# A change to a kernel

A Trainium2 kernel in raw Bass. Each change is traced through the code before it is run; then its result is given, and at the end why.

## The inputs

From the reference program:

~~~python
kernel_name = 'mk_seq_postln_d2_jaxref_r8_4bdee6'
~~~

The reference program's inputs, by name, type and shape:

~~~text
L0_attn_x: float32 [8, 256, 256]
L0_attn_Wq: float32 [16, 128, 256]
L0_attn_Wk: float32 [16, 128, 256]
L0_attn_Wv: float32 [16, 128, 256]
L0_ffn_router_w: float32 [256, 16]
L0_ffn_router_b: float32 [16]
L0_ffn_expert_w: float32 [256, 256]
L0_ffn_expert_b: float32 [256]
L1_attn_W: float32 [512, 256]
L1_attn_b: float32 [512]
L1_ffn_rms_weight: float32 [256]
L1_ffn_router_w: float32 [256, 8]
L1_ffn_w_gate: float32 [8, 256, 128]
L1_ffn_w_up: float32 [8, 256, 128]
L1_ffn_w_down: float32 [8, 128, 256]
L1_ffn_sw_gate: float32 [256, 128]
L1_ffn_sw_up: float32 [256, 128]
L1_ffn_sw_down: float32 [128, 256]
~~~

## The kernel

This version passes the check below. Parts that the changes do not touch are left out, as marked.

~~~python
from contextlib import ExitStack
import concourse.bass as bass
from concourse import mybir
F32 = mybir.dt.float32
BF16 = mybir.dt.bfloat16
I32 = mybir.dt.int32
F32R = mybir.dt.float32r
ACT = mybir.ActivationFunctionType
ALU = mybir.AluOpType
AX = mybir.AxisListType
P = 128
NB, T, C = 8, 256, 256
TT = T // P
NT = NB * TT
HC = 128
NH, HD = 16, 8
# ... lines 17 to 34 left out
ROWS = 27
N_LATER = 6
FILL_SLOTS = (9, 10)
Q_LATE = 1
VB = 4
LAG = 3
VW = 32
NEG = -1.0e30
SCALE = float(HD) ** -0.5
# ... lines 44 to 50 stand in the diff
Q = 4
QT = NT // Q
QN = QT * P
ON_DVE = 3
BEGIN = (0, 1, 3, 5)
FIRST_EXPERT = 13
MISC = 14
def program(nc, x_in, Wq, Wk, Wv, r0_w, r0_b, e0_w, e0_b, W1, b1, rms_w, r1_w, w_gate, w_up, w_down,
            sw_gate, sw_up, sw_down, out):
    with ExitStack() as whole:
        def keep(name, shape, dt=F32):
            return whole.enter_context(nc.sbuf_tensor(name, shape, dt))
        m = Kept()
        m.x = keep("x", [P, NT, C])
        m.y0 = keep("y0", [P, NT, C])
        m.sg = keep("sg", [P, NT, E0])
        m.ident = keep("ident", [P, P])
        m.half_neg = keep("half_neg", [P, NT])
# ... lines 69 to 74 stand in the diff
        m.b1 = keep("b1s", [P, 4])
        m.rms = keep("rms", [P, 2])
        m.r1w = keep("r1w", [P, 2, E1])
        m.r1_hi = keep("r1_hi", [P, 2, E1])
        m.r1_lo = keep("r1_lo", [P, 2, E1])
        m.w_lo = keep("w_lo", [P, 3, E1 + 1, 2, FF])
        m.w_hi = keep("w_hi", [P, 3, E1 + 1, 2, FF])
# ... lines 82 to 87 stand in the diff
    pass
def attention(nc, m, x_in, Wq, Wk, Wv, r0_w, r0_b, e0_w, e0_b, W1, b1, rms_w, r1_w, w_gate, w_up, w_down,
              sw_gate, sw_up, sw_down):
    with ExitStack() as ctx:
        x, sg, ident, half_neg, y0 = m.x, m.sg, m.ident, m.half_neg, m.y0
        def sb(name, shape, dt=F32):
            return ctx.enter_context(nc.sbuf_tensor(name, shape, dt))
        def psum(name, shape, dt=F32):
            return ctx.enter_context(nc.psum_tensor(name, shape, dt))
        def sem(name):
            return ctx.enter_context(nc.semaphore(name))
        def at_least(eng, s, n):
            if n > 0:
                eng.wait_ge(s, n)
# ... lines 102 to 106 left out
        in_T = sb("in_T", [P, 2, T])
        xT = sb("xT", [P, 2, 2, T])
# ... lines 109 to 111 left out
        kT = sb("kT", [P, 2, PAIRS, T], BF16)
        qT = sb("qT", [P, 2, 2, PAIRS, T], BF16)
# ... lines 114 to 117 left out
        nmT = sb("nmT", [2 * 3 * PAIRS, T], BF16)
        probs = sb("probs", [P, 2, 6, 512])
        oT = sb("oT", [P, 2, 2, 2, T])
# ... lines 121 to 135 left out
        ld_x = [sem(f"ld_x{b}") for b in range(NB)]
# ... lines 137 to 141 left out
        a_ps, a_max = sem("a_ps"), sem("a_max")
        nm_tok, nmT_ps, nmT_sb, nm_rows = sem("nm_tok"), sem("nmT_ps"), sem("nmT_sb"), sem("nm_rows")
        b_ps, b_exp, b_cut, pv_ps, o_sb = sem("b_ps"), sem("b_exp"), sem("b_cut"), sem("pv_ps"), sem("o_sb")
        ot_ps = sem("ot_ps")
        ln_mv, ln_rs, ln_x = sem("ln_mv"), sem("ln_rs"), sem("ln_x")
        xT_ps, xT_sb = sem("xT_ps"), sem("xT_sb")
        lg_ps, lg_in, lg_sub, lg_exp, s_tok = sem("lg_ps"), sem("lg_in"), sem("lg_sub"), sem("lg_exp"), sem("s_tok")
        o_div, added, filled = sem("o_div"), sem("added"), sem("filled")
        v_fixed, q_zero = sem("v_fixed"), sem("q_zero")
# ... lines 151 to 156 stand in the diff
            return [0 <= s + ahead[n] < NB for n in range(MISC)]
        NMT, QKV0, QKV1, FILL2, FILL3, XT, LG, OT0, OT1, Y0, Y1, FILL0, FILL1, INT = range(MISC)
        ahead = {NMT: -1, QKV0: 1, QKV1: 1, FILL2: 0, FILL3: 0, XT: -3, LG: -3, OT0: -2, OT1: -2, Y0: -3, Y1: -3,
                 FILL0: 1, FILL1: 1, INT: 2}
        fills = [FILL0, FILL1, FILL2, FILL3]
        emptied = {NMT: (nmT_sb, 1, 1), OT0: (o_div, 2, 1), OT1: (o_div, 2, 2), INT: (inT_sb, 1, 1),
                   QKV0: (part_r, 2, 1), QKV1: (part_r, 2, 2), XT: (xT_sb, 1, 1),
                   LG: (lg_in, 1, 1), FILL0: (q_sb, 8, 2), FILL1: (q_sb, 8, 4),
# ... lines 165 to 177 left out
        def _(sp):
            sp.dma_start(x[:, 0:TT, :], x_in[0].rearrange("(n p) c -> p n c", p=P)).then_inc(ld_x[0], 16)
            for i, w in enumerate((Wq, Wk, Wv)):
# ... lines 181 to 183 left out
            for b in range(1, NB):
# ... lines 185 to 191 left out
            for dst, src in later:
                sp.dma_start(dst, src, allow_slow_non_contiguous=True).then_inc(ld_later, 16)
            def expert_in(e):
                if e >= 2:
                    sp.wait_ge(wlo_ok, 3 * (e - 1))
                gate, up, down = (sw_gate, sw_up, sw_down) if e == 0 else (w_gate[e - 1], w_up[e - 1], w_down[e - 1])
                sp.dma_start(w_in[:, e % 2, 0], gate.rearrange("(k p) f -> p k f", p=P)).then_inc(ld_e[e], 16)
                sp.dma_start(w_in[:, e % 2, 1], up.rearrange("(k p) f -> p k f", p=P)).then_inc(ld_e[e], 16)
                sp.dma_start(w_in[:, e % 2, 2], down.rearrange("f (k d) -> f k d", k=2)).then_inc(ld_e[e], 16)
            expert_in(0)
            for b in range(NB):
# ... lines 203 to 208 left out
            sp.wait_ge(ld_later, 16 * N_LATER)
# ... lines 210 to 212 left out
        def _(pool):
# ... lines 214 to 221 left out
            pool.affine_select(out=causal[:, :, :], in_=causal[:, :, :], compare_op=ALU.is_ge, fill=NEG, base=0,
                               pattern=[[0, 4], [-1, P]], channel_multiplier=1).then_inc(consts, 1)
            beside = vaug[:, :, :, :, HD:].rearrange("p b t h d -> p (b t h) d")
            pool.memset(beside, 0.0).then_inc(v_fixed, 1)
            pool.wait_ge(v_fixed, 1)
            pool.memset(beside[:, :, 0:1], 1.0).then_inc(v_fixed, 1)
            for par in range(2):
                other = slice(64 - 64 * par, P - 64 * par)
                pool.wait_ge(*((v_fixed, 2) if par == 0 else (q_zero, 1)))
# ... lines 231 to 236 stand in the diff
                pool.affine_select(out=m.same[:, 0, :], in_=m.same[:, 0, :], compare_op=ALU.not_equal, fill=1.0,
                                   base=-E0 * c, pattern=[[-1, E0]], channel_multiplier=1).then_inc(masks, 1)
            pool.wait_ge(masks, NB + 1)
            pool.tensor_copy(m.same[:, 1:, :], m.same[:, 0:1, :].to_broadcast([P, NB - 1, E0])).then_inc(masks, 1)
            pool.wait_ge(masks, NB + 2)
            pool.affine_select(out=m.before[:, :, :], in_=m.same[:, :, :], compare_op=ALU.is_gt, fill=0.0, base=0,
                               pattern=[[E0, NB], [0, E0]], channel_multiplier=-1).then_inc(masks, 1)
            def cut(b, u, lo, hi):
                pool.wait_ge(b_exp, 12 * b + 6 * u + hi)
                w = P if lo == 0 else T
                part = probs[:, u, lo:hi, :].rearrange("p c (h t) -> p (c h) t", t=w)[:, :, 0:P]
                pool.affine_select(out=part, in_=part, compare_op=ALU.is_ge, fill=0.0, base=0,
                                   pattern=[[0, 8], [1, P]], channel_multiplier=-1).then_inc(b_cut, 1)
            def add_attn(b):
                for t in range(TT):
                    pool.wait_ge(o_div, TT * b + t + 1)
                    xv = x[:, TT * b + t, 0:HC].rearrange("p (r a d) -> p a r d", a=2, d=HD)
                    pool.tensor_tensor(xv, xv, attn[:, t, :, :, :], ALU.add).then_inc(added, 1)
            def scales(b):
                pool.wait_ge(ln_mv, b + 1)
                at_least(pool, ln_x, TT * b)
                pool.tensor_tensor(rstd[:, :], mv[:, :, 1], half_neg[:, 0:TT], ALU.pow).then_inc(ln_rs, 1)
                pool.wait_ge(ln_rs, 2 * b + 1)
                pool.tensor_tensor(shift[:, :], mv[:, :, 0], rstd[:, :], ALU.mult).then_inc(ln_rs, 1)
            def weights_low(r):
                pool.wait_ge(whi_ok, r + 1)
                pool.tensor_tensor(weight_row(m.w_lo, r).bitcast(F32R), raw_row(r), weight_row(m.w_hi, r), ALU.subtract
                                   ).then_inc(wlo_ok, 1)
            def add_bias(b):
                pool.wait_ge(y0_sb, TT * (b + 1))
                yv = y0[:, TT * b:TT * (b + 1), :]
                pool.tensor_tensor(yv, yv, m.e0b[:, :].unsqueeze(1).to_broadcast([P, TT, C]), ALU.add
                                   ).then_inc(y0_ok, 1)
            for s in range(-2, NB + 3):
                cur, prev = 0 <= s - 1 < NB, 0 <= s - 2 < NB
                if 0 <= s - 3 < NB:
# ... lines 273 to 279 left out
                    add_attn(s - 2)
                if cur:
                    cut(s - 1, 1, 0, 2)
                for r in rows_of(s):
                    weights_low(r)
                if s == NB:
                    pool.wait_ge(r1_ok, 1)
                    pool.tensor_tensor(m.r1_lo[:, :, :].bitcast(F32R), m.r1w[:, :, :], m.r1_hi[:, :, :], ALU.subtract
# ... lines 288 to 293 stand in the diff
        N_CONST = 3
        @block.scalar
        def _(act):
            act.wait_ge(wT_ps, 1)
            act.copy(wT[:, :], misc[0][:, 0:3 * P]).then_inc(wT_sb, 1)
            def nmT_out(b):
                act.wait_ge(nmT_ps, b + 1)
                at_least(act, nm_rows, 32 * b)
                act.copy(nmT[:, :], misc[NMT % 2][:, :].bitcast(BF16)[0:48, 0:T]).then_inc(nmT_sb, 1)
            def inT_out(b):
                act.wait_ge(inT_ps, b + 1)
                act.copy(in_T[:, b % 2, :], misc[INT % 2][:, 0:T]).then_inc(inT_sb, 1)
            def qkv_out(b, t):
# ... lines 307 to 313 left out
                act.copy(vaug[:, b % VB, t, :, 0:HD],
# ... lines 315 to 317 left out
                act.copy(stacks[:, b % 2, :, t, :, 0:HD],
                         bank[:, 0:2 * P].rearrange("p (a h d) -> p a h d", a=2, d=HD)).then_inc(part_a, 1)
            def exps(b, k):
# ... lines 321 to 323 left out
                if k % 6 == 0:
                    at_least(act, pv_ps, 2 * b + u - 1)
                act.activation(probs[:, u, k % 6, :], bbank[n % 3][:, :], ACT.Exp, scale=SCALE).then_inc(b_exp, 1)
            def o_out(b, u):
                act.wait_ge(pv_ps, 2 * b + u + 1)
                if u == 0:
                    at_least(act, ot_ps, TT * (b - 1))
                act.copy(oT[:, b % 2, u, :, :], obank[:, :].rearrange("p (a t) -> p a t", a=2)).then_inc(o_sb, 1)
            def xT_out(b):
                act.wait_ge(xT_ps, b + 1)
                at_least(act, y0_ps, TT * (b - 1))
                act.copy(xT[:, b % 2, :, :],
                         misc[XT % 2][:, :].rearrange("p (k t) -> p k t", k=2)).then_inc(xT_sb, 1)
            def y0_out(b, t):
                act.wait_ge(y0_ps, TT * b + t + 1)
                act.copy(y0[:, TT * b + t, :], misc[(Y0 + t) % 2][:, 0:C]).then_inc(y0_sb, 1)
            def weights_high(r):
                if r % 3 == 0:
                    act.wait_ge(ld_e[r // 3], 48)
                act.copy(weight_row(m.w_hi, r).bitcast(F32R), raw_row(r)).then_inc(whi_ok, 1)
            def fill_out(b, f):
# ... lines 345 to 347 left out
                act.copy(kT[:, b % 2, 2 * f:2 * f + 2, :], fill_view(b, f)[:, 1]).then_inc(k_sb, 1)
            def normalise(b):
                act.wait_ge(ln_rs, 2 * b + 2)
                for t in range(TT):
                    xv = x[:, TT * b + t, :]
                    act.activation(xv, xv, ACT.Identity, bias=shift[:, t:t + 1], scale=rstd[:, t:t + 1]
# ... lines 354 to 357 left out
            for s in range(-2, NB + 3):
                def has(n):
                    return uses(s)[n]
                for k in range(12):
# ... lines 362 to 372 left out
                    if k in FILL_SLOTS and has(FILL0):
                        fill_out(s + 1, FILL_SLOTS.index(k))
                    elif k == 11 and has(INT):
                        inT_out(s + 2)
                    b, kb = (s - 2, k + 12 - LAG) if k < LAG else (s - 1, k - LAG)
                    if 0 <= b < NB:
                        exps(b, kb)
                    if k in SPLIT_SLOTS:
# ... lines 381 to 386 stand in the diff
                    if k == V1_SLOTS[1] and has(OT0):
                        o_out(s - 2, 1)
                    if k == 11 and has(NMT):
                        o_out(s - 1, 0)
                    if k == SOFT_SLOT + 1 and has(LG):
                        lg_out(s - 3)
        @block.vector
        def _(dve):
            ticks = [0]
            def tick(ins):
                ticks[0] += 1
                ins.then_inc(dve_c, 1)
                return ticks[0]
# ... lines 400 to 404 left out
            def maxima(b, k):
# ... lines 406 to 409 left out
                if k == 0:
                    at_least(dve, nm_tok, b)
# ... lines 412 to 414 left out
            def neg_max(b):
                dve.wait_ge(a_max, 12 * (b + 1))
                at_least(dve, nmT_ps, b)
                v = tick(dve.tensor_scalar(nm[:, :, :, 0, :], mx[:, :, :, :], -1.0, None, ALU.mult))
                for i in range(2):
                    dve.wait_ge(dve_c, v)
                    src = mx if i == 0 else nmr
                    v = tick(dve.scalar_tensor_tensor(
                        nmr[:, :, :, :].rearrange("p t a r -> p (t a) r"),
                        src[:, :, :, :].rearrange("p t a r -> p (t a) r"), -1.0 if i == 0 else 1.0,
                        nm[:, :, :, i, :].rearrange("p t a r -> p (t a) r"), ALU.mult, ALU.subtract))
                    dve.wait_ge(dve_c, v)
                    w = dve.tensor_copy(nm[:, :, :, i + 1, :], nmr[:, :, :, :])
                    if i == 0:
                        v = tick(w)
                    else:
                        w.then_inc(nm_tok, 1)
            def qk_rest(b, t):
                dve.wait_ge(part_a, TT * b + t + 1)
                at_least(dve, parts, TT * (b - 1) + t + 1)
                dve.tensor_tensor(rest[:, t, :].rearrange("p (a h d) -> p a h d", a=2, d=HD),
                                  misc[(QKV0 + t) % 2][:, 0:2 * P].rearrange("p (a h d) -> p a h d", a=2, d=HD),
                                  stacks[:, b % 2, :, t, :, 0:HD], ALU.subtract).then_inc(part_r, 1)
            def qk_parts(b, t):
                stack = stacks[:, b % 2]
                q, k = stack[:, 0, t, :, :], stack[:, 1, t, :, :]
                first = stack[:, :, t, :, 0:HD]
                dve.wait_ge(part_r, TT * b + t + 1)
                dve.tensor_copy(rest_b[:, t, :], rest[:, t, :]).then_inc(part_b, 1)
                dve.tensor_copy(q[:, :, HD:3 * HD].rearrange("p h (i d) -> p h i d", i=2),
                                     first[:, 0].unsqueeze(2).to_broadcast([P, NH, 2, HD]))
                dve.tensor_copy(k[:, :, 3 * HD:4 * HD], first[:, 1])
                dve.tensor_copy(k[:, :, 5 * HD:6 * HD], first[:, 1])
# ... lines 448 to 453 left out
                dve.tensor_tensor(q[:, :, 5 * HD:6 * HD], rst[:, 0], sec[:, 0], ALU.subtract)
                dve.tensor_tensor(k[:, :, 2 * HD:3 * HD], rst[:, 1], sec[:, 1], ALU.subtract).then_inc(parts, 1)
# ... lines 456 to 464 left out
            def residual(b, t):
# ... lines 466 to 468 left out
                at_least(dve, o_div, tile)
                v = tick(dve.reciprocal(rden[:, :], o[:, :, HD]))
                dve.wait_ge(dve_c, v)
                at_least(dve, added, tile - 1)
                dve.tensor_tensor(attn[:, t, :, :, :].rearrange("p a r d -> p (a r) d"), o[:, :, 0:HD],
                                  rden[:, :].unsqueeze(2).to_broadcast([P, NH, HD]), ALU.mult
                                  ).then_inc(o_div, 1)
            def statistics(b):
                for t in range(TT):
                    dve.wait_ge(added, TT * b + t + 1)
                    v = tick(dve.bn_stats(bst[:, t, :], x[:, TT * b + t, :]))
                at_least(dve, ln_x, TT * b)
                for t in range(TT):
                    dve.wait_ge(dve_c, v)
                    v = tick(dve.bn_aggr(mv[:, t, :], bst[:, t, :]))
                dve.wait_ge(dve_c, v)
                tick(dve.tensor_scalar(mv[:, :, 0], mv[:, :, 0], -1.0, None, ALU.mult))
                dve.tensor_scalar(mv[:, :, 1], mv[:, :, 1], LN_EPS, None, ALU.add).then_inc(ln_mv, 1)
            def softmax_a(b):
                dve.wait_ge(lg_ps, b + 1)
                at_least(dve, lg_exp, b)
                dve.tensor_tensor(lg[:, :, :], misc[LG % 2][:, 0:TT * E0].rearrange("p (t e) -> p t e", e=E0),
                                  rb0[:, :].unsqueeze(1).to_broadcast([P, TT, E0]), ALU.add
                                  ).then_inc(lg_in, 1)
                dve.wait_ge(lg_in, b + 1)
                v = tick(dve.tensor_reduce(lgm[:, :], lg[:, :, :], AX.X, ALU.max))
                dve.wait_ge(dve_c, v)
                dve.tensor_tensor(lg[:, :, :], lg[:, :, :], lgm[:, :].unsqueeze(2).to_broadcast([P, TT, E0]),
                                  ALU.subtract).then_inc(lg_sub, 1)
            def softmax_b(b):
                dve.wait_ge(lg_exp, b + 1)
                sv = sg[:, TT * b:TT * (b + 1), :]
                v = tick(dve.tensor_reduce(lgm[:, :], sv, AX.X, ALU.add))
                dve.wait_ge(dve_c, v)
                v = tick(dve.reciprocal(lgm[:, :], lgm[:, :]))
                dve.wait_ge(dve_c, v)
                dve.tensor_tensor(sv, sv, lgm[:, :].unsqueeze(2).to_broadcast([P, TT, E0]), ALU.mult
                                  ).then_inc(s_tok, 1)
            for s in range(-2, NB + 3):
                def has(n):
                    return uses(s)[n]
                for k in range(12):
# ... lines 511 to 518 left out
                    if 0 <= s < NB:
# ... lines 520 to 531 left out
        def _(pe):
# ... lines 533 to 538 left out
            def scores_a(b, k):
# ... lines 540 to 547 left out
                at_least(pe, a_max, n - 1)
                w = P if c < 2 else T
# ... lines 550 to 552 left out
                for j, pair in enumerate(pairs):
# ... lines 554 to 556 left out
            def scores_b(b, k):
# ... lines 558 to 562 left out
                at_least(pe, b_exp, n - 2)
                w, t0, s0 = (P, P, P) if c < 2 else (T, 0, 0)
                for j, pair in enumerate(pairs):
                    mm = pe.matmul(bank[:, j * w:(j + 1) * w], kT[:, b % 2, pair, s0:s0 + P],
                                   qT[:, b % 2, par, pair, t0:T], start=True, stop=True)
                mm.then_inc(b_ps, 1)
            def values(b, u, par):
                if par == 0:
                    pe.wait_ge(b_cut, 4 * b + 2 * u + 2)
                    at_least(pe, o_sb, 2 * b + u)
                for j in range(4):
                    h = 8 * u + 2 * j + par
                    pe.matmul(obank[32 * j:32 * j + 32, par * T:(par + 1) * T], vaug[:, b % VB, 0, h, :],
                              probs[:, u, 2 + 2 * (j // 2) + par, (j % 2) * T:(j % 2 + 1) * T],
                              start=True, stop=False)
                for j in range(4):
                    h = 8 * u + 2 * j + par
                    mm = pe.matmul(obank[32 * j:32 * j + 32, par * T + P:(par + 1) * T], vaug[:, b % VB, 1, h, :],
# ... lines 581 to 646 left out
            def y0_tile(b, t):
                free_bank(b - ahead[Y0], Y0 + t)
                if b == 0 and t == 0:
                    pe.wait_ge(ld_later, 16 * N_LATER)
# ... lines 651 to 654 left out
            for s in range(-2, NB + 3):
                def has(n):
                    return uses(s)[n]
                for k in range(12):
                    if 0 <= s < NB:
# ... lines 660 to 680 left out
                    if 0 <= b < NB:
                        scores_b(b, kb)
                    if k in V1_SLOTS and has(OT0):
                        values(s - 2, 1, k - V1_SLOTS[0])
                    if k in (10, 11) and has(NMT):
                        values(s - 1, 0, k - 10)
def rest_of_layers(nc, m, out):
    with ExitStack() as ctx:
        x, sg, ident, half_neg, y0 = m.x, m.sg, m.ident, m.half_neg, m.y0
        def sb(name, shape, dt=F32):
            return ctx.enter_context(nc.sbuf_tensor(name, shape, dt))
        def psum(name, shape, dt=F32):
            return ctx.enter_context(nc.psum_tensor(name, shape, dt))
        def sem(name):
            return ctx.enter_context(nc.semaphore(name))
        def at_least(eng, s, n):
            if n > 0:
                eng.wait_ge(s, n)
        w_hi, w_lo, r1_hi, r1_lo = m.w_hi, m.w_lo, m.r1_hi, m.r1_lo
        prob = sb("prob", [P, 2, P])
# ... lines 701 to 708 stand in the diff
        gsum = sb("gsum", [P, NT])
        w1T = sb("w1T", [P, 2, 2 * C])
        w1T_hi = sb("w1T_hi", [P, 2, 2 * C])
        w1T_lo = sb("w1T_lo", [P, 2, 2 * C])
        x2_hi = sb("x2_hi", [P, 2, 2, QN])
        x2_lo = sb("x2_lo", [P, 2, 2, QN])
        b1h = sb("b1h", [P, 2])
        hid = y0[:, :, :].rearrange("p (q n) c -> p q (n c)", q=Q).rearrange("p q (k t) -> p q k t", k=2)
        with ExitStack() as first:
            gate = first.enter_context(nc.sbuf_tensor("gate", [P, Q, 2, QN], F32))
            val = first.enter_context(nc.sbuf_tensor("val", [P, Q, 2, QN], F32))
# ... lines 720 to 733 left out
        w1 = sb("w1", [P, NT, E1])
        half = sb("half", [P, 2, QN])
        act_in = sb("act_in", [P, 2, QN])
        act_hi = sb("act_hi", [P, 2, QN])
        act_lo = sb("act_lo", [P, 2, QN])
        tr = [psum(f"tr{i}", [P, 512]) for i in range(2)]
        mm = [psum(f"mm{i}", [P, 512]) for i in range(4)]
        zb, gb, ub = mm[0:2], mm[2], mm[3]
# ... lines 742 to 747 stand in the diff
        rr_ok = sem("rr_ok")
        ln_dve = [sem(f"ln{i}_dve") for i in range(3)]
        ln_act = [sem(f"ln{i}_act") for i in range(3)]
        x2_ps, x2_sb = sem("x2_ps"), sem("x2_sb")
        z_ps, z_sb, g_ok, scanned, h_ps, h_add = (sem("z_ps"), sem("z_sb"), sem("g_ok"), sem("scanned"),
                                                  sem("h_ps"), sem("h_add"))
        sq_ok, ms_ok, xr_ok, xr_ps, hT_ok = sem("sq_ok"), sem("ms_ok"), sem("xr_ok"), sem("xr_ps"), sem("hT_ok")
        lg_ps, lg_sub, lg_exp, w_ok = sem("lg1_ps"), sem("lg1_sub"), sem("lg1_exp"), sem("w_ok")
        gu_ps, sil_ok, act_ok, dn_ps, dn_add = sem("gu_ps"), sem("sil_ok"), sem("act_ok"), sem("dn_ps"), sem("dn_add")
        dve_c, act_c = sem("dve_c2"), sem("act_c2")
        stored = sem("stored")
        x2_low, w1_low = sem("x2_low"), sem("w1_low")
# ... lines 760 to 765 stand in the diff
        for t in range(FIRST_EXPERT + Q * EX + 2):
            stages = [(t - b, q) for q, b in enumerate(BEGIN) if 0 <= t - b < STAGES]
            steps.append((t - FIRST_EXPERT, stages))
        tr_uses = []
        for _, stages in steps:
            for g, q in stages:
                if g in (TURN, HID, TURN1, ROUTE0):
                    tr_uses.append((g, q))
        tr_read = {TURN: x2_low, HID: h_add, TURN1: hlo_ok}
        block = ctx.enter_context(nc.Block())
        def tr_free(pe, g, q, i):
# ... lines 777 to 779 left out
            before = tr_uses[:k] if i == 0 else [u for u in tr_uses[:k] if u[0] != ROUTE0]
            if not before:
                return pe.wait_ge(g_sb, 1)
            pg, pq = before[-1]
# ... lines 784 to 794 left out
        def normalise(eng, i, q, tiles):
            eng.wait_ge(ln_rs[i], 2 * (q + 1))
            for n in tiles:
                n += QT * q
                if eng is nc.scalar:
                    w = nc.scalar.activation(x[:, n, :], x[:, n, :], ACT.Identity, bias=shift[:, n:n + 1],
                                             scale=rstd[:, n:n + 1])
                else:
                    w = eng.tensor_scalar(x[:, n, :], x[:, n, :], rstd[:, n:n + 1], shift[:, n:n + 1], ALU.mult,
                                          ALU.add)
# ... lines 805 to 807 left out
            eng.wait_ge(ln_act[i], (QT - ON_DVE) * (q + 1))
        @block.sync
        def _(sp):
            for q in range(Q):
                normed(sp, 2, q)
                for h in range(2):
                    sp.dma_start(out[2 * q + h].rearrange("(n p) c -> p n c", p=P),
                                 x[:, QT * q + TT * h:QT * q + TT * (h + 1), :]).then_inc(stored, 16)
# ... lines 816 to 821 stand in the diff
                                   ).then_inc(w1_low, 1)
            def scales(i, q):
                n0, n1 = QT * q, QT * (q + 1)
                pool.wait_ge(ln_mv[i], q + 1)
                if i > 0:
                    normed(pool, i - 1, q)
                pool.tensor_tensor(rstd[:, n0:n1], mv[:, n0:n1, 1], half_neg[:, 0:QT], ALU.pow
                                   ).then_inc(ln_rs[i], 1)
                pool.wait_ge(ln_rs[i], 2 * q + 1)
                pool.tensor_tensor(shift[:, n0:n1], mv[:, n0:n1, 0], rstd[:, n0:n1], ALU.mult).then_inc(ln_rs[i], 1)
            def sigmoid(q, k):
                pool.wait_ge(z_sb, 4 * q + 2 * k + 1)
                gv = gate[:, q, k, :]
                pool.tensor_scalar(gv, gv, 0.5, 0.5, ALU.mult, ALU.add).then_inc(g_ok, 1)
# ... lines 836 to 848 left out
            def expert(i, side):
                if i < Q * EX:
                    pool.wait_ge(hi_ok, i + 1)
                    at_least(pool, dn_ps, 2 * (i - 1))
                    for h in range(2):
                        at = slice(h * QN // 2, (h + 1) * QN // 2)
                        pool.tensor_tensor(act_lo[:, i % 2, at].bitcast(F32R), act_in[:, i % 2, at], act_hi[:, i % 2, at],
                                           ALU.subtract).then_inc(lo_ok, 1)
                if i > 0 and i % EX == 0:
                    scales(2, i // EX - 1)
                side()
# ... lines 860 to 870 stand in the diff
                    act.wait_ge(x2_ps, 2 * q + k + 1)
                    at_least(act, z_ps, 4 * (q - 1))
                    act.copy(x2_hi[:, q % 2, k, :].bitcast(F32R), tr[k][:, :]).then_inc(x2_sb, 1)
            def squash(q, k):
                act.wait_ge(z_ps, 4 * q + 2 * k + 1)
                act.activation(gate[:, q, k, :], zb[0][:, :], ACT.Tanh, bias=b1h[:, k:k + 1],
                               scale=0.5).then_inc(z_sb, 1)
                act.wait_ge(z_ps, 4 * q + 2 * k + 2)
                act.activation(val[:, q, k, :], zb[1][:, :], ACT.Tanh,
                               bias=m.b1[:, 2 + k:3 + k]).then_inc(z_sb, 1)
            def squares(q):
                normed(act, 1, q)
                for n in range(QT * q, QT * (q + 1)):
                    at_least(act, sq_ok, n)
                    act.activation(sq[:, :], x[:, n, :], ACT.Square, accum_out=ss[:, n:n + 1]).then_inc(sq_ok, 1)
            def hT_out(q):
                for k in range(2):
                    act.wait_ge(xr_ps, 2 * q + k + 1)
                    act.activation(hT_hi[:, q, k, :].bitcast(F32R), tr[k][:, :], ACT.Copy,
# ... lines 890 to 907 left out
            def expert(i, side):
                if 0 < i <= Q * EX:
                    j = i - 1
                    act.wait_ge(act_ok, j + 1)
                    at_least(act, dn_ps, 2 * (j - 1))
                    act.copy(act_hi[:, j % 2, :].bitcast(F32R), act_in[:, j % 2, :]).then_inc(hi_ok, 1)
                if i < Q * EX:
                    act.wait_ge(gu_ps, 2 * i + 1)
                    at_least(act, act_ok, i - 1)
                    act.activation(half[:, i % 2, :], gb[:, :], ACT.Tanh, scale=0.5).then_inc(sil_ok, 1)
                if i > 1 and i % EX == 1:
                    normalise(act, 2, i // EX - 1, range(ON_DVE, QT))
                side()
            follow(stage, expert)
        @block.vector
        def _(dve):
            ticks = [0]
            def tick(ins):
# ... lines 926 to 961 stand in the diff
            v = tick(dve.tensor_tensor(lim[:, 1:2], lim[:, 0:1], tot[:, 1:2], ALU.subtract))
            dve.wait_ge(dve_c, v)
            v = tick(dve.tensor_tensor(lim[:, :], lim[:, :], tot[:, 3:5], ALU.subtract))
            dve.wait_ge(dve_c, v)
            for j in range(2):
                v = tick(dve.scalar_tensor_tensor(tie[:, j, :], nth[:, j, :], lim[:, j:j + 1], tie[:, j, :],
                                                  ALU.is_le, ALU.mult))
            dve.wait_ge(dve_c, v)
            v = tick(dve.tensor_tensor(over[:, :, :], over[:, :, :], tie[:, :, :], ALU.add))
            dve.wait_ge(dve_c, v)
            dve.tensor_tensor(over[:, :, :], over[:, :, :], prob[:, :, :], ALU.mult).then_inc(chosen, 1)
            dve.wait_ge(g_ps, 1)
            dve.tensor_reduce(gsum[:, :].rearrange("p (j c) -> p j c", j=2),
                              tr[0][:, 0:2 * P].rearrange("p (j c e) -> p j c e", j=2, e=E0), AX.X, ALU.add
                              ).then_inc(g_sb, 1)
            dve.wait_ge(g_sb, 1)
            def statistics(i, q):
                n0, n1 = QT * q, QT * (q + 1)
                for n in range(n0, n1):
                    v = tick(dve.bn_stats(bst[:, n, :], x[:, n, :]))
                dve.wait_ge(dve_c, v)
                for n in range(n0, n1):
                    v = tick(dve.bn_aggr(mv[:, n, :], bst[:, n, :]))
                dve.wait_ge(dve_c, v)
                tick(dve.tensor_scalar(mv[:, n0:n1, 0], mv[:, n0:n1, 0], -1.0, None, ALU.mult))
                dve.tensor_scalar(mv[:, n0:n1, 1], mv[:, n0:n1, 1], LN_EPS, None, ALU.add).then_inc(ln_mv[i], 1)
            def add_experts(q):
                for n in range(QT * q, QT * (q + 1)):
                    v = tick(dve.scalar_tensor_tensor(x[:, n, :], y0[:, n, :], gsum[:, n:n + 1], x[:, n, :],
                                                      ALU.mult, ALU.add))
                dve.wait_ge(dve_c, v)
                statistics(0, q)
            def recur(q):
                for k in range(2):
                    dve.wait_ge(g_ok, 2 * q + k + 1)
                    dve.wait_ge(z_sb, 4 * q + 2 * k + 2)
                    for h in range(2):
                        at = slice(T * h, T * (h + 1))
                        w = dve.tensor_tensor_scan(hid[:, q, k, at], gate[:, q, k, at], val[:, q, k, at], 0.0,
                                                   ALU.mult, ALU.add)
                    w.then_inc(scanned, 1)
            def add_hidden(q):
                for i in range(2):
                    dve.wait_ge(h_ps, 2 * q + i + 1)
                    xv = x[:, QT * q + 2 * i:QT * q + 2 * i + 2, :]
                    dve.tensor_tensor(xv, xv, tr[i][:, :].rearrange("p (n c) -> p n c", n=2), ALU.add
# ... lines 1008 to 1010 left out
            def mean_square(q):
                n0, n1 = QT * q, QT * (q + 1)
                dve.wait_ge(sq_ok, n1)
                dve.tensor_scalar(ss[:, n0:n1], ss[:, n0:n1], 1.0 / C, RMS_EPS, ALU.mult, ALU.add).then_inc(ms_ok, 1)
            def over_rms(q):
                dve.wait_ge(rr_ok, q + 1)
                at_least(dve, xr_ps, 2 * q)
                for t in range(QT):
                    n = QT * q + t
                    dve.tensor_scalar(xr[:, t, :], x[:, n, :], rr[:, n:n + 1], None, ALU.mult).then_inc(xr_ok, 1)
            def h_low(q):
                for k in range(2):
                    dve.wait_ge(hT_ok, 2 * q + k + 1)
                    dve.scalar_tensor_tensor(hT_lo[:, q, k, :].bitcast(F32R), tr[k][:, :], m.rms[:, k:k + 1],
                                             hT_hi[:, q, k, :], ALU.mult, ALU.subtract).then_inc(hlo_ok, 1)
            wide = [P, QT, E1]
            def route_in(q):
                dve.wait_ge(lg_ps, q + 1)
                at_least(dve, w_ok, q)
                z = tr[0][:, 0:QT * E1].rearrange("p (n e) -> p n e", e=E1)
                v = tick(dve.tensor_reduce(red[:, :], z, AX.X, ALU.max))
                dve.wait_ge(dve_c, v)
                dve.tensor_tensor(lg1[:, :, :], z, red[:, :].unsqueeze(2).to_broadcast(wide), ALU.subtract
                                  ).then_inc(lg_sub, 1)
            def route_out(q):
                dve.wait_ge(lg_exp, q + 1)
                v = tick(dve.tensor_reduce(red[:, :], p1[:, :, :], AX.X, ALU.add))
                dve.wait_ge(dve_c, v)
                v = tick(dve.reciprocal(red[:, :], red[:, :]))
                dve.wait_ge(dve_c, v)
                v = tick(dve.tensor_tensor(p1[:, :, :], p1[:, :, :], red[:, :].unsqueeze(2).to_broadcast(wide),
                                           ALU.mult))
                dve.wait_ge(dve_c, v)
                for n in range(QT):
                    v = tick(dve.max(top[:, n, :], p1[:, n, :]))
                dve.wait_ge(dve_c, v)
                v = tick(dve.tensor_tensor(red[:, :], top[:, :, 0], top[:, :, 1], ALU.add))
                v = tick(dve.memset(top[:, :, TOP1:], -1.0))
                dve.wait_ge(dve_c, v)
                v = tick(dve.reciprocal(red[:, :], red[:, :]))
                wv = w1[:, QT * q:QT * (q + 1), :]
                for n in range(QT):
                    v = tick(dve.match_replace(out=w1[:, QT * q + n, :], in_to_replace=top[:, n, :],
                                               in_values=p1[:, n, :], imm_value=0.0))
                dve.wait_ge(dve_c, v)
                v = tick(dve.tensor_tensor(wv, p1[:, :, :], wv, ALU.subtract))
                dve.wait_ge(dve_c, v)
                dve.scalar_tensor_tensor(wv, wv, 0.5, red[:, :].unsqueeze(2).to_broadcast(wide), ALU.mult, ALU.mult
                                         ).then_inc(w_ok, 1)
            def stage(g, q):
# ... lines 1061 to 1064 left out
                elif g == TURN:
                    for k in range(2):
                        dve.wait_ge(x2_sb, 2 * q + k + 1)
                        at_least(dve, z_ps, 4 * (q - 1))
                        dve.tensor_tensor(x2_lo[:, q % 2, k, :].bitcast(F32R), tr[k][:, :], x2_hi[:, q % 2, k, :],
                                          ALU.subtract).then_inc(x2_low, 1)
# ... lines 1071 to 1086 left out
            def gated(i):
                h = half[:, i % 2, :]
                dve.wait_ge(sil_ok, i + 1)
                dve.scalar_tensor_tensor(h, h, 1.0, gb[:, :], ALU.add, ALU.mult).then_inc(mul_ok, 1)
                dve.wait_ge(gu_ps, 2 * (i + 1))
                dve.wait_ge(mul_ok, i + 1)
                at_least(dve, lo_ok, 2 * (i - 1))
                dve.tensor_tensor(act_in[:, i % 2, :], h, ub[:, :], ALU.mult
                                  ).then_inc(act_ok, 1)
            def add_down(i):
# ... lines 1097 to 1099 left out
                for t in range(QT):
# ... lines 1101 to 1107 left out
                    dve.scalar_tensor_tensor(x[:, n, :], d, share, x[:, n, :], ALU.mult, ALU.add
# ... lines 1109 to 1121 left out
        @block.tensor
        def _(pe):
            for j in range(2):
                w = pe.transpose(tr[0][:, j * P:(j + 1) * P],
                                 sg[:, NB * j:NB * (j + 1), :].rearrange("p c e -> p (c e)"), ident[:, :])
            w.then_inc(pr_ps, 1)
            for k in range(2):
                for d in range(4):
                    w = pe.transpose(mm[k][:, d * P:(d + 1) * P], m.w1_nat[:, d, k * P:(k + 1) * P], ident[:, :])
# ... lines 1131 to 1143 stand in the diff
            w.then_inc(g_ps, 1)
            pe.wait_ge(w1_low, 2)
            def x2_T(q):
                normed(pe, 0, q)
                for k in range(2):
                    tr_free(pe, TURN, q, k)
                    for t in range(QT):
                        w = pe.transpose(tr[k][:, t * P:(t + 1) * P], x[:, QT * q + t, k * P:(k + 1) * P],
                                         ident[:, :])
                    w.then_inc(x2_ps, 1)
            def three_passes(dst, a, b, first=True, last=True):
                for n, (u, v) in enumerate(((0, 0), (0, 1), (1, 0))):
                    w = pe.matmul(dst, a[u].bitcast(F32R), b[v].bitcast(F32R), start=first and n == 0,
                                  stop=last and n == 2)
                return w
            def linear(q, k):
                for j in range(2):
                    d = 2 * j + k
                    at_least(pe, z_sb, 4 * q + 2 * k + j - 1)
# ... lines 1163 to 1169 left out
            def hidden_T(q):
                pe.wait_ge(scanned, 2 * (q + 1))
                for i in range(2):
                    tr_free(pe, HID, q, i)
                    for t in range(2):
                        for k in range(2):
                            n = 2 * i + t
                            w = pe.transpose(tr[i][:, (2 * t + k) * P:(2 * t + k + 1) * P],
                                             hid[:, q, k, n * P:(n + 1) * P], ident[:, :])
                    w.then_inc(h_ps, 1)
            def h_T(q):
                pe.wait_ge(xr_ok, QT * (q + 1))
                for k in range(2):
                    tr_free(pe, TURN1, q, k)
                    for t in range(QT):
                        w = pe.transpose(tr[k][:, t * P:(t + 1) * P], xr[:, t, k * P:(k + 1) * P], ident[:, :])
                    w.then_inc(xr_ps, 1)
            def logits(q):
                pe.wait_ge(hlo_ok, 2 * (q + 1))
                tr_free(pe, ROUTE0, q, 0)
                for t in range(QT):
                    for k in range(2):
                        at = slice(t * P, (t + 1) * P)
                        w = three_passes(tr[0][:, t * E1:(t + 1) * E1], (hT_hi[:, q, k, at], hT_lo[:, q, k, at]),
# ... lines 1194 to 1206 left out
            def gate_up(i):
# ... lines 1208 to 1210 left out
                for j, (bank, free) in enumerate(((gb, mul_ok), (ub, act_ok))):
                    at_least(pe, free, i)
# ... lines 1213 to 1216 left out
            def down(i):
                e = i % EX
                pe.wait_ge(hi_ok, i + 1)
                for t in range(QT):
                    if t % 2 == 0:
                        pe.wait_ge(lo_ok, 2 * i + t // 2 + 1)
                        at_least(pe, dn_add, QT * (i - 1) + t + 2)
# ... lines 1224 to 1240 left out
def kernel(**inputs):
# ... lines 1242 to 1250 left out
    out = nc.dram_tensor("out", (NB, T, C), F32, kind="ExternalOutput").ap()
    program(nc, *args, out)
    return run_bass_kernel_spmd(nc, [arrays], core_ids=[0]).results[0]["out"]
~~~

## The check

Each version is built for the chip and then run in the instruction-level simulator with its race detector on. The run must end, and the outputs must be finite and agree with the reference within bounds. A version can fail by a data race, a semaphore race, a deadlock, NaN or inf, wrong values, a read of memory that it has not written, or a refusal by the build. The simulator fills memory that was never written with NaN and refuses most reads of bytes that still belong to an earlier tile. The race detector takes semaphore waits and drains, with what follows from them, as order. Queue order serves between TensorE's matmuls and transposes, except in the row-tile case below; on another engine it does not order a compute instruction's write after an earlier compute instruction's read, whatever the distance. It also counts as data races, when nothing orders them, two engines on one PSUM bank and 32-partition quadrant, reads included; two matmuls from different row tiles of one tiling mode into one bank and quadrant; and two Pool instructions in which different Q7 cores both read or both write the same 16 partitions, the cores being counted from each operand's start partition. A wait on an engine's compute instruction covers its earlier compute instructions. Most reads of SBUF or PSUM bytes last written under another tensor's name are refused, padding included.

## Change 1, to the kernel above

~~~diff
--- before.py
+++ after.py
@@ -44,7 +44,9 @@
 LN_EPS = 1e-5
 E0 = 16
 TOP = NB * T // E0
-BITS = 30
+BITS, LOW = 30, 14
+ROUNDS, FIRST_LOW = BITS // 2, (BITS - LOW) // 2
+N_TABLES = 6 + 2 * (ROUNDS + 1) + 4
 E1, TOP1 = 8, 2
 FF = 128
 RMS_EPS = 1e-6
@@ -69,6 +71,11 @@
         m.same = keep("same", [P, NB, E0], BF16)
         m.before = keep("before", [P, NB, E0], BF16)
         m.ones = keep("ones", [P, P])
+        m.step = keep("step", [P, ROUNDS + 1, 4])
+        m.sign = keep("sign", [P, 4])
+        m.fan = keep("fan", [P, 4])
+        m.fans = keep("fans", [P, ROUNDS + 1, 4])
+        m.first = keep("first", [P, 2, 4])
         m.e0w = keep("e0w", [P, 2, C])
         m.e0b = keep("e0b", [P, C])
         m.w1_nat = keep("w1_nat", [P, 4, C])
@@ -82,6 +89,8 @@
         attention(nc, m, x_in, Wq, Wk, Wv, r0_w, r0_b, e0_w, e0_b, W1, b1, rms_w, r1_w, w_gate, w_up, w_down,
                   sw_gate, sw_up, sw_down)
         rest_of_layers(nc, m, out)
+def quantum(r):
+    return 2.0 ** (BITS - LOW - 2 - 2 * r)
 def weight_row(weights, r):
     return weights[:, r % 3, r // 3].rearrange("p k f -> p (k f)")
 class Kept:
@@ -151,6 +160,7 @@
         dve_c, act_c, pool_c = sem("dve_c"), sem("act_c"), sem("pool_c")
         ld_later, masks = sem("ld_later"), sem("masks")
         ld_e = [sem(f"ld_e{e}") for e in range(E1 + 1)]
+        tables = sem("tables")
         y0_ps, y0_sb, y0_ok = sem("y0_ps"), sem("y0_sb"), sem("y0_ok")
         whi_ok, wlo_ok, r1_ok = sem("whi_ok"), sem("wlo_ok"), sem("r1_ok")
         def uses(s):
@@ -231,6 +241,20 @@
                 pool.memset(qT[other, :, par, :, :].bitcast(F32), 0.0).then_inc(q_zero, 1)
             pool.wait_ge(q_zero, 2)
             pool.memset(m.ones[:, :], 1.0).then_inc(pool_c, 1)
+            pool.memset(m.sign[:, 0:3], 1.0).then_inc(tables, 1)
+            pool.memset(m.sign[:, 3:4], -1.0).then_inc(tables, 1)
+            for j in range(4):
+                pool.memset(m.fan[:, j:j + 1], -3.0 if j == 3 else float(j)).then_inc(tables, 1)
+            pool.wait_ge(tables, 6)
+            for r in range(ROUNDS + 1):
+                pool.tensor_scalar(m.step[:, r, :], m.sign[:, :], quantum(r), None, ALU.mult).then_inc(tables, 1)
+                pool.tensor_scalar(m.fans[:, r, :], m.fan[:, :], quantum(r), None, ALU.mult).then_inc(tables, 1)
+            for i, unit in enumerate((1.0, 2.0 ** -LOW)):
+                pool.tensor_scalar(m.first[:, i, :], m.sign[:, :], -0.5 * unit, None, ALU.mult).then_inc(tables, 1)
+            pool.wait_ge(tables, N_TABLES - 2)
+            for i in range(2):
+                pool.tensor_tensor(m.first[:, i, :], m.first[:, i, :], m.fans[:, i * FIRST_LOW, :], ALU.add
+                                   ).then_inc(tables, 1)
             pool.memset(m.same[:, 0, :], 0.0).then_inc(masks, 1)
             for c in range(NB):
                 pool.wait_ge(masks, c + 1)
@@ -288,6 +312,7 @@
                                        ).then_inc(r1_ok, 1)
                 if 0 <= s - 3 < NB:
                     add_bias(s - 3)
+            pool.wait_ge(tables, N_TABLES)
             pool.wait_ge(y0_ok, NB)
             pool.wait_ge(wlo_ok, ROWS)
             pool.wait_ge(r1_ok, 2)
@@ -381,6 +406,7 @@
                         for r in rows_of(s)[SPLIT_SLOTS.index(k):SPLIT_SLOTS.index(k) + 1]:
                             weights_high(r)
                     if k == 9 and s == NB:
+                        act.wait_ge(ld_later, 16 * N_LATER)
                         act.copy(m.r1_hi[:, :, :].bitcast(F32R), m.r1w[:, :, :]).then_inc(r1_ok, 1)
                     if k == NORM_SLOT and has(XT):
                         normalise(s - 3)
@@ -701,8 +727,18 @@
         over = sb("over", [P, 2, P])
         tie = sb("tie", [P, 2, P])
         nth = sb("nth", [P, 2, P])
-        cand = sb("cand", [P, 1], I32)
-        flip = sb("flip", [P, 1], I32)
+        upper = sb("upper", [P, 2 * P], I32)
+        lower = sb("lower", [P, 2 * P], I32)
+        frac = sb("frac", [P, 2 * P])
+        fine = sb("fine", [P, 2 * P])
+        junk = sb("junk", [P, 2 * P], BF16)
+        above = sb("above", [P, 2 * P], BF16)
+        thr = sb("thr", [P, 2, 4])
+        pre = sb("pre", [P, 4])
+        met = sb("met", [P, 3])
+        kth = sb("kth", [P, 1])
+        cand = sb("cand", [P, 1])
+        need = sb("need", [P, 3])
         cnt = sb("cnt", [P, 3], BF16)
         lim = sb("lim", [P, 2])
         tot = sb("tot", [P, 5])
@@ -742,6 +778,8 @@
         dn = [psum(f"dn{i}", [P, 512]) for i in range(2)]
         pr_ps, pr_sb, w1_ps, w1_sb = sem("pr_ps"), sem("pr_sb"), sem("w1_ps"), sem("w1_sb")
         cand_ok, counted, totals = sem("cand_ok"), sem("counted"), sem("totals")
+        counted_a, lower_ok, frac_ok, fine_ok = sem("counted_a"), sem("lower_ok"), sem("frac_ok"), sem("fine_ok")
+        prob_ok = sem("prob_ok")
         chosen, g_ps, g_sb = sem("chosen"), sem("g_ps"), sem("g_sb")
         ln_mv = [sem(f"ln{i}_mv") for i in range(3)]
         ln_rs = [sem(f"ln{i}_rs") for i in range(3)]
@@ -760,6 +798,8 @@
         mul_ok, hi_ok, lo_ok = sem("mul_ok"), sem("hi_ok"), sem("lo_ok")
         hlo_ok = sem("hlo_ok")
         EX = E1 + 1
+        def thresholds(r):
+            return m.first[:, r // FIRST_LOW, :] if r in (0, FIRST_LOW) else thr[:, r % 2, :]
         (ADD, NORM, TURN, LIN0, LIN1, SCAN, HID, NORM1, RMS, SCALE1, TURN1, ROUTE0, ROUTE1) = range(13)
         STAGES = 13
         steps = []
@@ -816,6 +856,8 @@
             sp.wait_ge(stored, 16 * NB)
         @block.gpsimd
         def _(pool):
+            pool.wait_ge(lower_ok, 1)
+            pool.tensor_scalar(frac[:, :], lower[:, :], 2.0 ** -LOW, -0.5, ALU.mult, ALU.add).then_inc(frac_ok, 1)
             for k in range(2):
                 pool.wait_ge(w1_sb, 2 * (k + 1))
                 pool.tensor_tensor(w1T_lo[:, k, :].bitcast(F32R), w1T[:, k, :], w1T_hi[:, k, :], ALU.subtract
@@ -860,11 +902,26 @@
             follow(stage, expert)
         @block.scalar
         def _(act):
+            def count(r):
+                act.wait_ge(cand_ok, r)
+                if r == 0:
+                    act.wait_ge(pr_sb, 1)
+                if r == FIRST_LOW:
+                    act.wait_ge(fine_ok, 1)
+                values = upper if r < FIRST_LOW else fine
+                act.activation(junk[:, :], values[:, :], ACT.Sign, bias=thresholds(r)[:, 3:4],
+                               accum_out=cnt[:, 2:3]).then_inc(counted_a, 1)
+            count(0)
+            act.wait_ge(lower_ok, 1)
+            act.copy(prob[:, :, :], tr[0][:, 0:2 * P].rearrange("p (j t) -> p j t", j=2)).then_inc(prob_ok, 1)
             for k in range(2):
                 act.wait_ge(w1_ps, k + 1)
                 act.copy(w1T_hi[:, k, :].bitcast(F32R), mm[k][:, :]).then_inc(w1_sb, 1)
                 act.copy(w1T[:, k, :], mm[k][:, :]).then_inc(w1_sb, 1)
+                count(k + 1)
             act.mul(b1h[:, :], m.b1[:, 0:2], 0.5).then_inc(act_c, 1)
+            for r in range(3, ROUNDS):
+                count(r)
             act.wait_ge(act_c, 1)
             def x2_out(q):
                 for k in range(2):
@@ -926,36 +983,50 @@
                 ticks[0] += 1
                 ins.then_inc(dve_c, 1)
                 return ticks[0]
+            v = tick(dve.memset(need[:, 0:2], float(TOP)))
+            v = tick(dve.memset(need[:, 2:3], 2.0 * TOP - NB * T))
             dve.wait_ge(pr_ps, 1)
-            dve.tensor_copy(prob[:, :, :], tr[0][:, 0:2 * P].rearrange("p (j t) -> p j t", j=2)).then_inc(pr_sb, 1)
-            dve.memset(cand[:, :], 1 << (BITS - 1)).then_inc(cand_ok, 1)
+            bits = tr[0][:, 0:2 * P].bitcast(I32)
+            dve.tensor_scalar(upper[:, :], bits, LOW, None, ALU.logical_shift_right).then_inc(pr_sb, 1)
             dve.wait_ge(pr_sb, 1)
-            for r in range(BITS):
-                bit = 1 << (BITS - 1 - r)
-                dve.wait_ge(cand_ok, r + 1)
-                at_least(dve, totals, r)
-                dve.tensor_scalar(over[:, :, :].rearrange("p j t -> p (j t)"),
-                                  prob[:, :, :].rearrange("p j t -> p (j t)"), cand[:, :].bitcast(F32), None,
-                                  ALU.is_ge, ALU.add, accum_out=cnt[:, 0:1]).then_inc(counted, 1)
+            for r in range(ROUNDS):
+                now, then = thresholds(r), thr[:, (r + 1) % 2, :]
+                at_least(dve, cand_ok, r)
+                if r == FIRST_LOW:
+                    dve.wait_ge(frac_ok, 1)
+                    dve.scalar_tensor_tensor(fine[:, :], upper[:, :], thr[:, r % 2, 0:1], frac[:, :], ALU.subtract,
+                                             ALU.add).then_inc(fine_ok, 1)
+                    dve.wait_ge(fine_ok, 1)
+                values = upper if r < FIRST_LOW else fine
+                for j in range(2):
+                    w = dve.tensor_scalar(above[:, :], values[:, :], now[:, 1 + j:2 + j], None, ALU.is_ge, ALU.add,
+                                          accum_out=cnt[:, j:j + 1])
+                w.then_inc(counted, 1)
+                if r == 0:
+                    dve.tensor_scalar(lower[:, :], bits, (1 << LOW) - 1, None, ALU.bitwise_and).then_inc(lower_ok, 1)
+                v = tick(dve.scalar_tensor_tensor(pre[:, :], m.sign[:, :], now[:, 0:1], m.fans[:, r + 1, :], ALU.mult,
+                                                  ALU.add))
                 dve.wait_ge(totals, r + 1)
-                v = tick(dve.tensor_scalar(flip[:, :], tr[1][:, r % 2:r % 2 + 1], float(TOP), float(bit), ALU.is_lt,
-                                           ALU.mult))
-                dve.wait_ge(dve_c, v)
-                dve.scalar_tensor_tensor(cand[:, :], flip[:, :], bit >> 1, cand[:, :], ALU.bitwise_xor,
-                                         ALU.bitwise_xor).then_inc(cand_ok, 1)
-            dve.wait_ge(cand_ok, BITS + 1)
-            dve.tensor_scalar(over[:, :, :].rearrange("p j t -> p (j t)"),
-                              prob[:, :, :].rearrange("p j t -> p (j t)"), cand[:, :].bitcast(F32), None, ALU.is_gt,
+                v = tick(dve.scalar_tensor_tensor(met[:, :], tr[1][:, 4 * (r % 2):4 * (r % 2) + 3], 1.0, need[:, :],
+                                                  ALU.mult, ALU.is_ge, accum_out=kth[:, :]))
+                dve.wait_ge(dve_c, v)
+                dve.scalar_tensor_tensor(then, m.step[:, r, :], kth[:, :], pre[:, :], ALU.mult, ALU.add
+                                         ).then_inc(cand_ok, 1)
+            dve.wait_ge(cand_ok, ROUNDS)
+            v = tick(dve.tensor_scalar(cand[:, :], thr[:, ROUNDS % 2, 0:1], 0.5 * 2.0 ** -LOW, None, ALU.add))
+            dve.wait_ge(dve_c, v)
+            dve.wait_ge(prob_ok, 1)
+            dve.tensor_scalar(over[:, :, :].rearrange("p j t -> p (j t)"), fine[:, :], cand[:, :], None, ALU.is_gt,
                               ALU.add, accum_out=cnt[:, 0:1])
             for j in range(2):
-                w = dve.tensor_scalar(tie[:, j, :], prob[:, j, :], cand[:, :].bitcast(F32), None, ALU.is_equal,
+                w = dve.tensor_scalar(tie[:, j, :], fine[:, j * P:(j + 1) * P], cand[:, :], None, ALU.is_equal,
                                       ALU.add, accum_out=cnt[:, 1 + j:2 + j])
             w.then_inc(counted, 1)
-            dve.wait_ge(counted, BITS + 1)
+            dve.wait_ge(counted, ROUNDS + 1)
             for j in range(2):
                 v = tick(dve.tensor_tensor_scan(nth[:, j, :], m.ones[:, :], tie[:, j, :], 0.0, ALU.mult, ALU.add))
-            dve.wait_ge(totals, BITS + 1)
-            v = tick(dve.tensor_copy(tot[:, :], tr[1][:, 2:7]))
+            dve.wait_ge(totals, ROUNDS + 1)
+            v = tick(dve.tensor_copy(tot[:, :], tr[1][:, 8:13]))
             dve.wait_ge(dve_c, v)
             v = tick(dve.tensor_scalar(lim[:, 0:1], tot[:, 0:1], -1.0, float(TOP), ALU.mult, ALU.add))
             dve.wait_ge(dve_c, v)
@@ -1131,13 +1202,15 @@
                 w.then_inc(w1_ps, 1)
             same = m.same[:, :, :].rearrange("p c e -> p (c e)")
             before = m.before[:, :, :].rearrange("p c e -> p (c e)")
-            for r in range(BITS):
+            for r in range(ROUNDS):
                 pe.wait_ge(counted, r + 1)
+                pe.wait_ge(counted_a, r + 1)
                 at_least(pe, cand_ok, r)
-                pe.matmul(tr[1][:, r % 2:r % 2 + 1], same, cnt[:, 0:1], start=True, stop=True).then_inc(totals, 1)
-            pe.wait_ge(counted, BITS + 1)
-            pe.matmul(tr[1][:, 2:5], same, cnt[:, :], start=True, stop=True)
-            pe.matmul(tr[1][:, 5:7], before, cnt[:, 1:3], start=True, stop=True).then_inc(totals, 1)
+                pe.matmul(tr[1][:, 4 * (r % 2):4 * (r % 2) + 3], same, cnt[:, :], start=True, stop=True
+                          ).then_inc(totals, 1)
+            pe.wait_ge(counted, ROUNDS + 1)
+            pe.matmul(tr[1][:, 8:11], same, cnt[:, :], start=True, stop=True)
+            pe.matmul(tr[1][:, 11:13], before, cnt[:, 1:3], start=True, stop=True).then_inc(totals, 1)
             pe.wait_ge(chosen, 1)
             for j in range(2):
                 w = pe.transpose(tr[0][:, j * P:(j + 1) * P], over[:, j, :], ident[:, :])
~~~

### Trace

1. Hunks in order.
- Constants: BITS=30, LOW=14, ROUNDS=15, FIRST_LOW=8, N_TABLES=6+32+4=42.
- Kept SBUF tables: `step`, `sign`, `fan`, `fans`, `first`.
- `quantum(r)` = 2^(14-2r).
- New semaphore `tables`.
- Pool fills the tables and waits for 42 at its end.
- ACT gains a wait on `ld_later` before `r1_hi`.
- `cand` and `flip` as I32 become `upper`, `lower`, `frac`, `fine`, `junk`, `above`, `thr`, `pre`, `met`, `kth`, `cand`, `need`.
- New semaphores `counted_a`, `lower_ok`, `frac_ok`, `fine_ok`, `prob_ok`, and `thresholds(r)`.
- Pool makes `frac`; ACT counts with Sign and copies `prob`; DVE searches two bits a round; PE sums three columns into tr[1] columns 0:3 or 4:7, and the totals into 8:13.

2. `tables` arithmetic. The sign memsets give 2 and the fan memsets 4, so `wait_ge(tables, 6)` is exact. Sixteen trips of two give 38 and the two `first` scalings 40 = N_TABLES-2. The two in-place adds give 42. Only Pool increments it. The memsets of `sign` (0:3, 3:4) and of `fan` (single columns) are disjoint. Every read follows a wait, and the in-place add follows wait 40. `fans` has 16 rows, and `m.fans[:, r + 1, :]` reaches 15 at r=14.

3. Initial thresholds. `sign`=[1,1,1,-1], `fan`=[0,1,2,-3]. `first[0]` = [-0.5, 16384-0.5, 32768-0.5, 0.5-49152]. DVE uses columns 1 and 2 directly; ACT uses column 3 as a bias, so Sign sees v-(49152-0.5). The half step means an integer v never gives Sign(0). `first[1]` uses 2^-14 as unit and fans[8], quantum 0.25, so the same form holds with h=2^-15.

4. Does the ACT count agree with `need`? The accumulated sign sum is 2·count-256 per partition. Eight partitions (`same` joins one expert over c) give 2·count-2048. `need[:, 2:3]` is 2·128-2048=-1792, so count>=128 is tested. The other columns compare with 128. BF16 `cnt` holds integers to 256 exactly, signed ones too. Closed.

5. Update. `kth` sums three met flags, 0 to 3. `pre` = sign·now0 + fans[r+1]; `then` = step[r]·kth + pre = sign·(now0+kth·q)+fans[r+1]. Column 3 is -(base'+3q'), again the bias form. Round 7 has q=1, ending the 16 upper bits; r=8 starts at 0.25 and r=14 has 2^-14. A probability is at most 1.0, bits 0x3F800000, below 2^30, so 30 bits suffice.

6. Does `fine` lose bits? thr[:,0,0] after round 7 is base-0.5. For upper=base the subtraction gives 0.5, adding lower·2^-14-0.5 gives lower·2^-14 exactly. For upper above base the result is at least 1; below base it is at most -2^-14, under the threshold -2^-15. Far values may round but stay on their side. `cand` = thr[:,1,0]+2^-15 is an exact multiple of 2^-14. `is_gt` and `is_equal` therefore select as before. Thr slots: r=7 writes slot 0, r=8 reads it for `fine` and takes `first[1]` as thresholds, r=8 writes slot 1, r=14 writes slot 1, and ROUNDS%2=1. Closed.

7. Operands. `logical_shift_right` and `bitwise_and` read the PSUM bits as I32 and write I32 in SBUF, the raw-bit form. `upper` read by `is_ge` is converted to fp32, exact below 2^24 as the Trainium skill's VectorE page states. The `met` instruction has one PSUM tensor (tr[1]) and one SBUF tensor, within the limit of one PSUM input. Pool reads only SBUF. All start at partition 0. ACT Sign with a BF16 accumulator output has no printed counterpart; DVE already wrote `cnt` that way. The line that would govern a low-precision refusal is not printed.

8. Waits of the rounds, r=0. ACT `count(0)` waits for `pr_sb` 1; DVE issues two counts (`counted` 1), then `lower`, then `pre`, then waits for totals 1. PE waits counted 1 and counted_a 1, both obtainable. `need` was written before the `pr_sb` instruction, whose wait covers it. r=1: ACT must first pass `lower_ok` and `w1_ps` 1; PE issued the w1 transposes before its rounds, so `count(1)` is reached. `count(2)` follows k=1, then 3 to 14: fifteen counts. r=8: Pool's `frac` needs only `lower_ok`, so `frac_ok` arrives; ACT waits `fine_ok`. r=14: totals 15, cand_ok 15. The closing counts raise `counted` to 16, PE answers totals 16. No cycle.

9. Overwrites between rounds. A round begins behind cand_ok r, which stands behind totals r, counted r and counted_a r, so `cnt`, `junk`, `pre`, `met` and `kth` are free. `thr[(r+1)%2]` was last read in round r-1 by ACT and DVE; `wait_ge(totals, r + 1)` covers both. DVE's final write of cnt[:,2:3] follows cand_ok 15, hence ACT's last count.

10. PSUM banks. tr[0]: DVE reads for `upper`, then `lower`; ACT copies only after `lower_ok` 1, and DVE reads it next after `g_ps`. PE rewrites it after `chosen`, which follows `prob_ok`. tr[1]: the PE matmul of round r waits cand_ok r, after DVE's read. Last columns 8:11 and 11:13 are read as 8:13. Clean.

11. Is `above` a race? Within a round, j=0 and j=1 both write `above[:, :]` with no wait between. No instruction ever reads `above`, so there is no read in the pair; the accumulator outputs are different columns. The check's rule for other engines speaks of a write after an earlier read, which this is not. The passing code does wait before rewriting `sq`, also a discarded output, so a detector that wants an edge between two writes of one engine would flag this pair. The Trainium skill does not say how such a pair is judged; both writes come from one in-order queue. It stays an open risk.

12. Block boundary and rest. `m.first`, `m.step`, `m.fans` are complete by Pool's `wait_ge(tables, N_TABLES)` before the first block ends. The `ld_later` wait on ACT at s=NB concerns DMAs issued with no dependence on it. The new second-stage SBUF is about 5.1 KiB; the total cannot be formed, as allocations are left out.

13. Weighing. Values, counts and bank use all close. The riskiest new access is the double write of `above`, with no reader and on one queue. The riskiest cross-engine access, ACT's copy of `prob` from tr[0] beside DVE, is closed by `act.wait_ge(lower_ok, 1)`. The forecast is a pass, with a data race on `above` as the main alternative.

Verdict before the run: it passes the check (chance of passing: 64 in 100).

### Result

The version was refused by the build.

~~~text
ValueError: Not accumulating in float32! This might be a precision bug. Fix or silence `with nc.allow_low_precision(reason=...):`
  line 91, in program: rest_of_layers(nc, m, out)
  line 903, in rest_of_layers: @block.scalar
  line 914, in _: count(0)
  line 912, in count: act.activation(junk[:, :], values[:, :], ACT.Sign, bias=thresholds(r)[:, 3:4],
~~~

## Trying a fix

The build refuses the call to `act.activation` at line 912, reached from `count(0)` at line 914, for not accumulating in float32. The change added that call: it sums 256 Sign results per partition straight into `accum_out=cnt[:, 2:3]`, and `cnt` is BF16; its discarded output `junk` is BF16 too. Step 7 left this open. The sums are integers of magnitude at most 256, so a later conversion to BF16 loses nothing. This repair supplies an fp32 accumulator and then a BF16 copy for PE, ordered by a semaphore. Keeping `cnt` BF16 keeps the single matmul with the BF16 `same`. The two unordered writes of `above`, step 11's open risk, are separated as well.

~~~diff
--- before.py
+++ after.py
@@ -732,6 +732,6 @@
         frac = sb("frac", [P, 2 * P])
         fine = sb("fine", [P, 2 * P])
-        junk = sb("junk", [P, 2 * P], BF16)
-        above = sb("above", [P, 2 * P], BF16)
+        junk = sb("junk", [P, 2 * P])
+        signs = sb("signs", [P, 1])
         thr = sb("thr", [P, 2, 4])
         pre = sb("pre", [P, 4])
@@ -911,5 +911,7 @@
                 values = upper if r < FIRST_LOW else fine
                 act.activation(junk[:, :], values[:, :], ACT.Sign, bias=thresholds(r)[:, 3:4],
-                               accum_out=cnt[:, 2:3]).then_inc(counted_a, 1)
+                               accum_out=signs[:, :]).then_inc(counted_a, 1)
+                act.wait_ge(counted_a, 2 * r + 1)
+                act.copy(cnt[:, 2:3], signs[:, :]).then_inc(counted_a, 1)
             count(0)
             act.wait_ge(lower_ok, 1)
@@ -1000,5 +1002,6 @@
                 values = upper if r < FIRST_LOW else fine
                 for j in range(2):
-                    w = dve.tensor_scalar(above[:, :], values[:, :], now[:, 1 + j:2 + j], None, ALU.is_ge, ALU.add,
+                    w = dve.tensor_scalar((over, tie)[j][:, :, :].rearrange("p j t -> p (j t)"), values[:, :],
+                                          now[:, 1 + j:2 + j], None, ALU.is_ge, ALU.add,
                                           accum_out=cnt[:, j:j + 1])
                 w.then_inc(counted, 1)
@@ -1205,5 +1208,5 @@
             for r in range(ROUNDS):
                 pe.wait_ge(counted, r + 1)
-                pe.wait_ge(counted_a, r + 1)
+                pe.wait_ge(counted_a, 2 * (r + 1))
                 at_least(pe, cand_ok, r)
                 pe.matmul(tr[1][:, 4 * (r % 2):4 * (r % 2) + 3], same, cnt[:, :], start=True, stop=True
~~~

Accumulator and elementwise output of Sign are now fp32, and the copy waits for count 2r+1 before PE waits for 2r+2. `signs` is rewritten only behind `cand_ok`, which follows PE's matmul and so the copy. `over` and `tie` are free during the rounds and rewritten behind `cand_ok`. Space grows by a few bytes, since `above` is gone. The remaining risk is a second fault that the refusal hid, such as another build rule or the `met` accumulation. Chance of passing: 73 in 100.

The patched version passed the check.

The run confirms that the build accepts the patched version and that its values and waits pass; it was not run on a chip. The patch cures the fault for the check: the Sign sum now accumulates in fp32. It gives up BF16 in `junk` and adds a wait and a copy to each ACT count. The fp32 `junk` and the use of `over` and `tie` in place of `above` were not tested alone, so neither is proven necessary. The message names no operand, and the patch makes both `junk` and the `accum_out` target fp32, so the run does not show which of the two dtypes the build tested.

## Why change 1 failed

The deciding rule comes from the build's message: this `act.activation` call is refused for not accumulating in float32, and `nc.allow_low_precision` would silence the refusal. It applies while the program is traced, so neither the waits nor the exactness of the sums can satisfy it. Before the change, ACT did not write `cnt`. The DVE `tensor_scalar` calls that accumulate into the BF16 `cnt` were accepted then, and still are in the patched version. Their elementwise outputs, `over` and `tie`, are fp32 in both; the calls of change 1 that write the BF16 `above` stand in the vector block, after the refused call, so the run does not show whether the build would take them.

On a chip. The build refuses this version, so no program exists and nothing reaches a chip.

The trace in hindsight. Step 7 reached the right operand and then left the question open: "DVE already wrote `cnt` that way. The line that would govern a low-precision refusal is not printed." The only evidence it offered was the acceptance of a DVE `tensor_scalar`, which says nothing of an ACT `activation`, another builder. The check names a refusal by the build as a failure, and `cnt`'s BF16 and the new `accum_out=cnt[:, 2:3]` are both printed. Nothing printed put the call under an allowance, so a refusal should have been named among the main risks. Step 4 proved the values exact, which does not answer a check on dtype.

Step 13 then left this out and named the double write of `above[:, :]` as the main alternative. Step 11's argument that no reader means little risk was weak: queue order is credited to TensorE, and the absence of a reader does not order two writes. Whether the detector would have flagged them was not run. The patched version lacks this pair, as the two trips of a round write `over` and `tie`.

To carry over. When a change adds an `accum_out` on an engine call, check the dtype of the tensor it lands in, the dtype of the elementwise output, and whether the call stands under `allow_low_precision`. Exact values, or another instruction kind already accumulating into the same tensor, do not show that the build accepts it.
